# A change to a kernel

A Trainium2 kernel in raw Bass. Each change is traced through the code before it is run; then its result is given, and at the end why.

## The inputs

The reference program's inputs, by name, type and shape:

~~~text
x: float32 [2, 1024, 256]
ctx_1024: float32 [2, 77, 256]
g_xattn: float32 [1]
g_ffn: float32 [1]
L0_xattn_Wq: float32 [256, 256]
L0_xattn_bq: float32 [256]
L0_xattn_Wk: float32 [256, 256]
L0_xattn_bk: float32 [256]
L0_xattn_Wv: float32 [256, 256]
L0_xattn_bv: float32 [256]
L0_ffn_gamma: float32 [256]
L0_ffn_beta: float32 [256]
L0_ffn_router_w: float32 [8, 256]
L0_ffn_W1: float32 [8, 256, 1024]
L0_ffn_W2: float32 [8, 1024, 256]
~~~

## The kernel

This version passes the check below. Parts that the changes do not touch are left out, as marked.

~~~python
from contextlib import ExitStack
import concourse.bass as bass
from concourse import mybir
ALU = mybir.AluOpType
ACT = mybir.ActivationFunctionType
AX = mybir.AxisListType
F32, F16, BF16, I32 = mybir.dt.float32, mybir.dt.float16, mybir.dt.bfloat16, mybir.dt.int32
P = 128
B, S, D = 2, 1024, 256
C = 77
KD = D // P
NT = B * S // P
G = 4
NG = NT // G
E, H = 8, 1024
HC = H // P
CX = C + E
TOP = 2
PAIRS = TOP * NT
GAP = 3
ACT_LANES = 8
TILES = max(GAP * k + min((TOP * B * S + (E - k) * (P - 1)) // P, (E - k) * B * S // P) for k in range(E))
EPS = 1e-5
TEMP = 1.5
BETA = 1.0 / D ** 0.5
FILL = [[0], [1], [2], [], []]
FILL_UPPER = [[0], [1], [2], [], [3]]
ROUTING_UPPER = [4]
LATE_LOWER = [[3], [4], [5], [6], [7], [], [8], [9], [], [10], [11], [], [12], [13], [], [14], [15]]
LATE_UPPER = [[n for n in ns if n not in ROUTING_UPPER + FILL_UPPER[NG]] for ns in LATE_LOWER]
W_SCALE, X_SCALE, H_SCALE = 64.0, 16.0, 16.0
CHUNK = KD * H
NW = 2 * E
AHEAD = 3
PEELED = len(LATE_LOWER)
WARM = [12, 6, 8, 12, 4]
UNUSED = TOP * B * S
SURE = 37
BODY = 6
def gated_attention_moe(nc, x, ctx, g_x, g_f, wq, bq, wk, bk, wv, bv, gamma, beta, router, w1, w2, out):
    with ExitStack() as stack:
        def sb(name, shape, dt=F32):
            return stack.enter_context(nc.sbuf_tensor(name, shape, dt))
        def sem(name):
            return stack.enter_context(nc.semaphore(name))
        u_rows = nc.dram_tensor("u_rows", [B * S, D], F32, kind="Internal").ap()
        z_rows = nc.dram_tensor("z_rows", [B * S + GAP * P, D], F32, kind="Internal").ap()
        w_rows = nc.dram_tensor("w_rows", [UNUSED + GAP * P, 1], F32, kind="Internal").ap()
        ps = stack.enter_context(nc.psum_tensor("ps", [P, 8, 512], F32))
        w = sb("w", [P, AHEAD * CHUNK + NW * 2 * CHUNK], F16)
        w_hi, w_lo = w[:, 0:NW * 2 * CHUNK], w[:, AHEAD * CHUNK:]
        def raw(n):
            return w_lo[:, n * 2 * CHUNK:(n + 1) * 2 * CHUNK].bitcast(F32)
        def half(which, n):
            return which[:, n * 2 * CHUNK:n * 2 * CHUNK + CHUNK]
        never_loaded = w[:, CHUNK:2 * CHUNK].bitcast(F32)
# ... lines 57 to 59 left out
        def view(start, cols, dt=F32):
            return arena[:, start:start + cols].bitcast(dt) if dt != F32 else arena[:, start:start + cols]
        xT = view(1024, KD * 512).rearrange("p (k t) -> p k t", k=KD)
        ub = view(3072, 2 * G * D).rearrange("p (n i d) -> p n i d", n=2, i=G)
        pr = view(5120, 2 * G * C).rearrange("p (n i c) -> p n i c", n=2, i=G)
        pT = view(5760, 512)
        wq_sb = setup[:, 0:512].rearrange("p (k n) -> p k n", k=KD)
        wk_sb = setup[:, 512:1024].rearrange("p (k n) -> p k n", k=KD)
        wv_sb = setup[:, 1024:1536].rearrange("p (k n) -> p k n", k=KD)
        wqT = setup[:, 1536:2048].rearrange("p (m d) -> p m d", m=KD)
        xn = [ap.rearrange("p (i d) -> p i d", i=G) for ap in (view(0, G * D), setup[:, 0:G * D])]
        ctxT = setup[:, 2048:2048 + KD * B * C].rearrange("p (k c) -> p k c", k=KD)
# ... lines 72 to 103 left out
        ident = sb("ident", [P, P])
        before = sb("before", [P, P], BF16)
        ones_b = sb("ones_b", [P, P], BF16)
        ones_f = sb("ones_f", [P, P])
# ... lines 108 to 114 left out
        bv_sb, g_sb = vectors[:, 0:D], vectors[:, D:D + 2]
        s_bias = vectors[:, D + 2:].rearrange("p (b c) -> p b c", b=B)
        tg = sb("tg", [P, 2])
        cols = sb("cols", [P, KD, 12])
        v_sb = sb("v_sb", [P, B * D])
        gk = sb("gk", [P, KD, B, CX])
        rg = sb("rg", [P, KD, E])
        rgc = gk[:, :, 0, C:CX]
        r_bias = sb("r_bias", [P, E])
        vr = sb("vr", [P, B, E])
        vT = setup[:, 1536:1536 + KD * B * C].rearrange("p (k b c) -> p k b c", k=KD, b=B)
        sd1 = sb("sd1", [P, 2, G])
        den = sb("den", [P, G])
        lg_x = sb("lg_x", [P, 2, G, E])
        ident_h = never_loaded[:, 768:768 + P // 2].bitcast(F16)
        stats = sb("stats", [P, G, 6])
        mv = sb("mv", [P, 2, 2, G, 2])
# ... lines 132 to 134 left out
        rstd2 = sb("rstd2", [P, 2, NG, G])
        less_mean = sb("less_mean", [P, NG, G])
        u_bias = sb("u_bias", [P, NG, G])
        res_scale = sb("res_scale", [P, 3, NG, G])
        x_bias = sb("x_bias", [P, 2, G])
        small = sb("small", [P, 4, G])
        lg = sb("lg", [P, G, E])
        top = sb("top", [P, NT, E])
        top_no = sb("top_no", [P, NT, E], mybir.dt.uint32)
        sel = sb("sel", [P, TOP, NT, E])
# ... lines 145 to 148 left out
        ecnt_i = sb("ecnt_i", [P, 2, E], I32)
        slot_w = sb("slot_w", [P, 3])
        etab = sb("etab", [1, TILES + 1], I32)
        smx = sb("smx", [P, 2, NT])
        wts = never_loaded[:, 832:832 + TOP * NT].rearrange("p (k t) -> p k t", k=TOP)
        x_in = [sem(f"x_in{g}") for g in range(NG)]
        rows_in, wq_in, wk_in, wv_in, vectors_in = (sem(n) for n in ("rows_in", "wq_in", "wk_in", "wv_in", "vectors_in"))
        x_biased = sem("x_biased")
        w_in = [sem(f"w_in{n}") for n in range(NW)]
        const_made, const_chain, edge_made, pad_written = (
            sem(n) for n in ("const_made", "const_chain", "edge_made", "pad_written"))
        w_hi_made, w_lo_made = sem("w_hi_made"), sem("w_lo_made")
        setup_pe, setup_copied, vectors_made = sem("setup_pe"), sem("setup_copied"), sem("vectors_made")
        ident_made, gates_made = sem("ident_made"), sem("gates_made")
        stats1, pow1, xn_made = sem("stats1"), sem("pow1"), sem("xn_made")
        x_turned, xT_made = sem("x_turned"), sem("xT_made")
        scored, centred, exped = sem("scored"), sem("centred"), sem("exped")
# ... lines 166 to 169 left out
        rg_summed, rg_centred, u_logits_read = sem("rg_summed"), sem("rg_centred"), sem("u_logits_read")
        logits_done, ranked = sem("logits_done"), sem("ranked")
# ... lines 172 to 191 left out
        N_ROWS, N_VECTORS = 6, 3
        N_CONST = 11
        x_view = x.rearrange("b (p i) d -> b p i d", p=P)
        u_view = u_rows.rearrange("(p t) d -> p t d", p=P)
        def group(ap, g):
            return ap[g // 2, :, G * (g % 2):G * (g % 2) + G, :]
        def weight_source(n):
            e = n // 2
            if n % 2 == 0:
                return w1[e].rearrange("(k p) n -> p k n", p=P)
            return w2[e].rearrange("(c p) n -> p c n", p=P)
        def run_tiles(eng, engine, step, drain, more=None):
            for j in range(SURE):
                step(j, j % BODY, j // 3)
            drain(SURE)
            eng.wait_ge(etab_made, 1)
            with eng.If(tiles_used(engine) > SURE):
                if more:
                    more()
                for j in range(SURE, TILES):
                    step(j, j % BODY, j // 3)
                drain(TILES)
        def tiles_used(engine):
            return nc.values_load(etab[0:1, TILES:TILES + 1], engines=(engine,), min_val=0, max_val=TILES,
                                  skip_runtime_bounds_check_because="a count of tiles, which the shapes bound")
        def late(which, j):
            return which[j] if isinstance(j, int) and j < PEELED else []
# ... lines 219 to 221 left out
            def load_x(g):
                sp.dma_start(xs[:, G * g:G * g + G, :], group(x_view, g)).then_inc(x_in[g], 16)
# ... lines 224 to 229 left out
            def load_weights(n):
                shape = "p (k n) -> p k n"
                sp.dma_start(raw(n).rearrange(shape, k=KD if n % 2 == 0 else HC), weight_source(n)).then_inc(w_in[n], 16)
# ... lines 233 to 254 left out
            def power_x(g):
                pool.wait_ge(stats1, g + 1)
                pool.tensor_tensor(rstd1[:, g % 2], var1[:, g % 2], expo[:], ALU.pow).then_inc(pow1, 1)
                if g >= 2:
                    pool.wait_ge(pow1, g + 1)
                    pool.tensor_tensor(x_bias[:, g % 2], x_bias[:, g % 2], rstd1[:, g % 2], ALU.mult).then_inc(x_biased, 1)
# ... lines 261 to 286 left out
            def numbers(ap, pattern, base, channel):
                pool.iota(ap, pattern=pattern, base=base, channel_multiplier=channel,
                          allow_small_or_imprecise_dtypes=True).then_inc(const_made, 1)
# ... lines 290 to 305 left out
            def gather(j):
                col = min(j, TILES - 1)
                pool.indirect_dma_start(out=ug[:, j % 4], out_offset=None, in_=u_rows,
                                        in_offset=bass.IndirectOffsetOnAxis(ap=src[:, col:col + 1], axis=0)
                                        ).then_inc(gathered[j % 4], 16)
# ... lines 311 to 315 left out
            def weigh(j):
                pool.indirect_dma_start(out=slot_w[:, j % 3:j % 3 + 1], out_offset=None, in_=w_rows,
                                        in_offset=bass.IndirectOffsetOnAxis(ap=pair[:, j:j + 1], axis=0)
                                        ).then_inc(weighed[j % 3], 16)
# ... lines 320 to 327 left out
            def add_rows(j):
                pool.wait_ge(y_out, j + 1)
                for i in range(GAP) if j == GAP else range(j - 1, j) if j > GAP else ():
                    pool.wait_ge(scattered[i % 3], 16 * (i // 3 + 1))
                pool.indirect_dma_start(out=z_rows, out_offset=bass.IndirectOffsetOnAxis(ap=dst[:, j:j + 1], axis=0),
                                        in_=ys[:, j % 3], in_offset=None, compute_op=ALU.add).then_inc(scattered[j % 3], 16)
            def rows_of(j):
                pool.wait_ge(rows_split, j - 3)
                gather(j)
# ... lines 337 to 361 left out
        def _(act):
            def upper(n):
                act.wait_ge(w_in[n], 16)
                if n >= 2:
                    act.wait_ge(w_lo_made, n - 1)
                act.activation(half(w_hi, n), raw(n), ACT.Copy, scale=W_SCALE).then_inc(w_hi_made, 1)
            def copy(to, of):
                act.activation(to, of, ACT.Copy).then_inc(setup_copied, 1)
            def turned_x(g):
                act.wait_ge(x_turned, g + 1)
                for k in range(KD):
                    act.activation(xT[:, k], ps[:, k], ACT.Copy).then_inc(xT_made, 1)
            def load_rows(to, of):
                act.dma_start(to, of).then_inc(rows_in, 16)
# ... lines 376 to 380 left out
            load_rows(rows[4:12], router)
            act.wait_ge(setup_pe, 1)
            copy(cols[:].rearrange("p k n -> p (k n)"), ps[:, 7, 0:24])
            copy(ctxT, ps[:, 6, 0:KD * B * C].rearrange("p (k c) -> p k c", k=KD))
            act.wait_ge(setup_copied, 1)
            for k in range(KD):
                act.activation(rg[:, k], cols[:, k, 4:12], ACT.Copy, scale=cols[:, k, 2:3]).then_inc(setup_copied, 1)
            act.wait_ge(setup_pe, 2)
            copy(wqT, ps[:, 4].rearrange("p (m d) -> p m d", m=KD))
            act.wait_ge(setup_pe, 3)
            for m in range(KD):
                act.activation(kT[:, m], ps[:, 5, m * B * C:(m + 1) * B * C], ACT.Identity,
                               bias=cols[:, m, 1:2]).then_inc(setup_copied, 1)
            turned_x(0)
            act.wait_ge(setup_pe, 4)
            for k in range(KD):
                copy(gk[:, k, :, 0:C], ps[:, 4, k * B * C:(k + 1) * B * C].rearrange("p (b c) -> p b c", b=B))
            act.wait_ge(vectors_made, 1)
            copy(s_bias[0:1, :, 0:C], ps[0:1, 7, 32:32 + B * C].rearrange("p (b c) -> p b c", b=B))
            copy(r_bias[:], ps[:, 7, 200:208])
            def norm_x(g):
                act.wait_ge(x_biased, g - 1)
                act.wait_ge(x_turned, g - 1)
                for i in range(G):
                    ins = act.activation(xn[g % 2][:, i], xs[:, G * g + i], ACT.Identity, bias=x_bias[:, g % 2, i:i + 1],
                                         scale=rstd1[:, g % 2, i:i + 1])
                ins.then_inc(xn_made, 1)
            def norm_u(g):
                act.wait_ge(pow2, g + 1)
                if g >= 2:
                    act.wait_ge(u_written[g - 2], 16)
                for i in range(G):
                    ins = act.activation(ub[:, g % 2, i], xs[:, G * g + i], ACT.Identity, bias=u_bias[:, g, i:i + 1],
                                         scale=rstd2[:, 0, g, i:i + 1])
                ins.then_inc(u_made, 1)
            def store_u(g):
                act.wait_ge(u_made, g + 1)
                act.dma_start(u_view[:, G * g:G * g + G, :], ub[:, g % 2]).then_inc(u_written[g], 16)
            for n in FILL_UPPER[0]:
                upper(n)
            for t in range(NG):
                act.wait_ge(centred, t + 1)
                for i in range(G):
                    ins = act.activation(pr[:, t % 2, i], ps[:, 2, i * CX:i * CX + C], ACT.Exp, scale=BETA,
                                         bias=small[:, 0, i:i + 1], accum_out=den[:, i:i + 1])
                ins.then_inc(exped, 1)
                if t == 0:
                    act.wait_ge(setup_pe, 5)
                    copy(v_sb[0:C], ps[0:C, 3])
                    act.activation(tg[:], ps[:, 5, 400:402], ACT.Tanh).then_inc(gates_made, 1)
                act.wait_ge(p_turned, t + 1)
                act.activation(pT[0:C], ps[0:C, 3], ACT.Copy).then_inc(pT_made, 1)
                if t + 1 < NG:
                    turned_x(t + 1)
                if t == 0:
                    act.wait_ge(setup_pe, 6)
                    copy(vT, ps[:, 6, 0:KD * B * C].rearrange("p (k b c) -> p k b c", k=KD, b=B))
                    act.wait_ge(setup_pe, 7)
                    copy(vr[0:C], ps[0:C, 6, 320:320 + B * E].rearrange("p (b e) -> p b e", b=B))
                if t >= 1:
                    norm_u(t - 1)
                    if t == 1:
                        norm_x(3)
                    for n in FILL_UPPER[t + 1][:1] if t >= 2 else ():
                        upper(n)
                    store_u(t - 1)
                for n in FILL_UPPER[t + 1][t >= 2:]:
                    upper(n)
                if t == 0:
                    norm_x(2)
            def residual(g):
                act.wait_ge(res_coded, 2 * g + 2)
                for t in range(G * g, G * g + G):
                    act.activation(xs[:, t], xs[:, t], ACT.Identity, bias=res_scale[:, 2, g, t % G:t % G + 1],
                                   scale=res_scale[:, 1, g, t % G:t % G + 1]).then_inc(res_made, 1)
            def write_z(part):
                act.wait_ge(res_made, part.stop)
                act.dma_start(z_rows[0:B * S].rearrange("(p t) d -> p t d", p=P)[:, part], xs[:, part]).then_inc(z_written, 16)
            act.wait_ge(gb_spread, 1)
            act.activation(setup[:, 1024:1024 + 2 * D], ps[:, 3], ACT.Copy, scale=X_SCALE).then_inc(gb_made, 1)
            half_nt = slice(0, NT // 2), slice(NT // 2, NT)
            residual(0)
# ... lines 463 to 470 left out
            for k in range(TOP):
                act.wait_ge(at_tile_made, k + 1)
                act.activation(coded[:, k, :, 0], at_tile[:, k], ACT.Copy, scale=choice_lane[:, k:k + 1]).then_inc(lanes_made, 1)
            act.wait_ge(u_written[NG - 1], 16)
            for n in range(PAIRS - ACT_LANES, PAIRS):
                act.activation(lane_off[:, n - PAIRS + ACT_LANES], lane_no[:], ACT.Abs, scale=-1.0,
                               bias=slot[:, 2, n:n + 1]).then_inc(lanes_off, 1)
            act.wait_ge(lanes_off, ACT_LANES)
            act.activation(at_lane[:, PAIRS - ACT_LANES:PAIRS], lane_off, ACT.Relu, scale=-1.0,
                           bias=ones_f[:, 0:1]).then_inc(act_lanes, 1)
            for n in ROUTING_UPPER:
                upper(n)
            act.wait_ge(w_centred, 1)
            act.activation(top[:], top[:], ACT.Exp, scale=1.0 / TEMP).then_inc(w_exped, 1)
            def place(j):
                return nc.values_load(etab[0:1, bass.ds(j, 1)] if not isinstance(j, int) else etab[0:1, j:j + 1],
                                      engines=(mybir.EngineType.Activation,), min_val=0, max_val=(E - 1) * 4 * CHUNK,
                                      skip_runtime_bounds_check_because="the table's entries are clamped to the experts")
            def fetch(j, b):
                if isinstance(j, int):
                    act.wait_ge(w_lo_made, 2 * min(j // GAP, E - 1) + 1)
                at = place(j)
                act.dma_start(w1_here[:, b, 0], w_hi[:, bass.ds(at, CHUNK)]).then_inc(w1_in[b], 16)
                act.dma_start(w1_here[:, b, 1], w_lo[:, bass.ds(at, CHUNK)]).then_inc(w1_in[b], 16)
            def turned_rows(j):
                act.wait_ge(uT_ready, j + 1)
                act.activation(xT_halves[:, j % 3], turned_halves, ACT.Copy).then_inc(x_ready, 1)
# ... lines 498 to 522 left out
            def drain(n):
                pass
            def more():
                for j in (SURE, SURE + 1):
                    fetch(j, j % 2)
            run_tiles(act, mybir.EngineType.Activation, step, drain, more)
        @block.vector
        def _(dve):
            steps = [0]
            def link(ins):
                steps[0] += 1
                ins.then_inc(dve_step, 1)
                dve.wait_ge(dve_step, steps[0])
            def lower(n):
                dve.wait_ge(w_hi_made, n + 1)
                dve.scalar_tensor_tensor(out=half(w_lo, n), in0=raw(n), scalar=W_SCALE, in1=half(w_hi, n),
                                         op0=ALU.mult, op1=ALU.subtract).then_inc(w_lo_made, 1)
            def moments(g, which):
                for i in range(G):
                    ins = dve.bn_stats(stats[:, i], xs[:, G * g + i])
                link(ins)
                for i in range(G):
                    ins = dve.bn_aggr(mv[:, which, g % 2, i], stats[:, i])
                link(ins)
            def variance_x(g):
                dve.wait_ge(x_in[g], 16)
                moments(g, 0)
                dve.tensor_scalar(x_bias[:, g % 2], mv[:, 0, g % 2, :, 0], -1.0, None, ALU.mult)
                dve.tensor_scalar(var1[:, g % 2], mv[:, 0, g % 2, :, 1], EPS, None, ALU.add).then_inc(stats1, 1)
            def norm_x(g):
                if g == 1:
                    dve.wait_ge(setup_pe, 3)
                dve.wait_ge(pow1, g + 1)
                for i in range(G):
                    ins = dve.tensor_scalar(xn[g % 2][:, i], xs[:, G * g + i], mv[:, 0, g % 2, i, 0:1],
                                            rstd1[:, g % 2, i:i + 1], ALU.subtract, ALU.mult)
                ins.then_inc(xn_made, 1)
            def spread_x(g):
                dve.wait_ge(pow1, g + 1)
                link(dve.tensor_tensor(sd1[:, g % 2], var1[:, g % 2], rstd1[:, g % 2], ALU.mult))
            def centre(g):
                dve.wait_ge(scored, g + 1)
                scores = ps[:, 2, 0:G * CX].rearrange("p (i c) -> p i c", i=G)
                if g >= 2:
                    spread_x(g)
                link(dve.tensor_reduce(small[:, 1], scores[:, :, 0:C], AX.X, ALU.max))
                link(dve.tensor_tensor(lg_x[:, g % 2], scores[:, :, C:CX], sd1[:, g % 2].unsqueeze(2).to_broadcast([P, G, E]),
                                       ALU.mult))
                dve.tensor_scalar(small[:, 0], small[:, 1], -BETA, None, ALU.mult).then_inc(centred, 1)
            def attend(g):
                dve.wait_ge(exped, g + 1)
                link(dve.reciprocal(small[:, 2], den[:]))
                if g == 0:
                    dve.wait_ge(gates_made, 1)
                link(dve.tensor_scalar(small[:, 3], small[:, 2], tg[:, 0:1], None, ALU.mult))
                dve.wait_ge(attended, g + 1)
                for i in range(G):
                    row = xs[:, G * g + i]
                    ins = dve.scalar_tensor_tensor(out=row, in0=ps[:, 4 + i // 2, D * (i % 2):D * (i % 2) + D],
                                                   scalar=small[:, 3, i:i + 1], in1=row, op0=ALU.mult, op1=ALU.add)
                ins.then_inc(x2_made, 1)
                dve.wait_ge(x2_made, g + 1)
                moments(g, 1)
                mean, var = mv[:, 1, g % 2, :, 0], mv[:, 1, g % 2, :, 1]
                dve.tensor_scalar(var2[:, 0, g], var, 1.0 + EPS, EPS * EPS, ALU.mult, ALU.add)
                dve.tensor_scalar(less_mean[:, g], mean, -1.0, None, ALU.mult)
                dve.tensor_scalar(var2[:, 1, g], var, EPS, None, ALU.add).then_inc(stats2, 1)
            def logits(g):
                dve.wait_ge(logits_done, g + 1)
                dve.tensor_tensor(lg[:], ps[:, 6 + g % 2, 0:G * E].rearrange("p (i e) -> p i e", i=G),
                                  small[:, 3].unsqueeze(2).to_broadcast([P, G, E]), ALU.mult).then_inc(u_logits_read, 1)
                dve.wait_ge(u_logits_read, g + 1)
                link(dve.tensor_tensor(lg[:], lg[:], lg_x[:, g % 2], ALU.add))
                dve.wait_ge(pow2, g + 1)
                link(dve.tensor_tensor(lg[:], lg[:], rstd2[:, 0, g].unsqueeze(2).to_broadcast([P, G, E]), ALU.mult))
                link(dve.tensor_tensor(lg[:], lg[:], r_bias[:].unsqueeze(1).to_broadcast([P, G, E]), ALU.add))
            def choose(g):
                own = slice(G * g, G * g + G)
                for i in range(G):
                    ins = dve.max(top[:, G * g + i], lg[:, i])
                link(ins)
                for i in range(G):
                    ins = dve.max_index(top_no[:, G * g + i], top[:, G * g + i], lg[:, i])
                link(ins)
                for k in range(TOP):
                    ins = dve.tensor_tensor(sel[:, k, own], expert_no[:],
                                            top_no[:, own, k:k + 1].to_broadcast([P, G, E]), ALU.is_equal)
                link(ins)
                dve.tensor_tensor(sel_sum[:, G * E * g:G * E * (g + 1)].rearrange("p (i e) -> p i e", i=G),
                                  sel[:, 0, own], sel[:, 1, own], ALU.add).then_inc(ranked, 1)
            dve.wait_ge(ident_made, 1)
            dve.tensor_copy(ident_h, ident[:]).then_inc(ident_h_made, 1)
            variance_x(0)
            norm_x(0)
# ... lines 617 to 623 left out
            for g in (0, 1):
                spread_x(g)
            variance_x(2)
            for t in range(NG):
                centre(t)
                if t == 1:
                    variance_x(3)
                for n in FILL[t]:
                    lower(n)
                if t == 2:
                    dve.wait_ge(const_made, N_CONST)
                if t >= 2:
                    choose(t - 2)
                if t >= 1:
                    logits(t - 1)
                attend(t)
            choose(NG - 2)
            logits(NG - 1)
            choose(NG - 1)
            dve.wait_ge(u_written[NG - 2], 16)
# ... lines 644 to 674 left out
            link(dve.scalar_tensor_tensor(out=pair, in0=dstf[:, 1], scalar=float(-NT), in1=dstf[:, 0],
                                          op0=ALU.add, op1=ALU.add))
            dve.tensor_scalar(src, pair, B * S - 1, None, ALU.bitwise_and).then_inc(index_made, 1)
            link(dve.tensor_scalar(slot_i2, pair, 12, 11, ALU.arith_shift_right, ALU.arith_shift_left))
            dve.wait_ge(index_made, 1)
            dve.tensor_tensor(dst, src, slot_i2, ALU.add).then_inc(dst_made, 1)
            dve.tensor_tensor(ecmp, tile_no[0:1].unsqueeze(2).to_broadcast([1, TILES, E]),
                              ecnt[0:1, 2].unsqueeze(1).to_broadcast([1, TILES, E]), ALU.is_ge).then_inc(dve_step, 1)
            steps[0] += 1
            dve.wait_ge(dve_step, steps[0])
# ... lines 685 to 698 left out
            def split_rows(j):
                dve.wait_ge(gathered[j % 4], 16 * (j // 4 + 1))
                dve.tensor_tensor(xg, ug[:, j % 4], g_row, ALU.mult).then_inc(xg_made, 1)
                dve.wait_ge(xg_made, j + 1)
                dve.tensor_tensor(xf, xg, b_row, ALU.add).then_inc(xf_made, 1)
                dve.wait_ge(xf_made, j + 1)
                if j > 1:
                    dve.wait_ge(uT_ready, j - 1)
                dve.tensor_copy(halves[:, j % 2, 0], xf).then_inc(xh_made, 1)
                dve.wait_ge(xh_made, j + 1)
                dve.tensor_tensor(halves[:, j % 2, 1], xf, halves[:, j % 2, 0], ALU.subtract).then_inc(rows_split, 1)
            def evacuate(j, s, turn):
                dve.wait_ge(y_ready, j + 1)
                if not isinstance(turn, int) or turn > 0:
                    dve.wait_ge(scattered[s], turn * 16)
                dve.wait_ge(weighed[s], turn * 16 + 16)
                dve.tensor_scalar(ys[:, s], ps[:, 7, 0:D], slot_w[:, s:s + 1], None, ALU.mult).then_inc(y_out, 1)
            def lower_hidden(j, s):
                for half in range(2):
                    part = slice(512 * half, 512 * half + 512)
                    dve.wait_ge(hh_made, j * 2 + (half + 1))
                    dve.scalar_tensor_tensor(out=hl[:, s, part], in0=ps[:, 2 + half], scalar=H_SCALE, in1=hh[:, s, part],
                                             op0=ALU.mult, op1=ALU.subtract).then_inc(split_done, 1)
            def step(j, phase, turn):
                s = phase % 3
                if 1 < j < SURE or j > SURE + 1:
                    evacuate(j - 2, (s + 1) % 3, turn - (s < 2))
                split_rows(j + 2)
                for n in late(LATE_LOWER, j)[:1]:
                    lower(n)
                lower_hidden(j, s)
                for n in late(LATE_LOWER, j)[1:]:
                    lower(n)
# ... lines 732 to 734 left out
            def drain(n):
                evacuate(n - 2, (n - 2) % 3, (n - 2) // 3)
                evacuate(n - 1, (n - 1) % 3, (n - 1) // 3)
            run_tiles(dve, mybir.EngineType.DVE, step, drain)
        @block.tensor
        def _(pe):
            def keep_warm(times, bank):
                for _ in range(times):
                    pe.matmul(ps[:, bank].rearrange("p (n q) -> p n q", n=4), ones_b[:],
                              ones_b[:].unsqueeze(1).to_broadcast([P, 4, P]), start=True, stop=True)
# ... lines 745 to 750 left out
            for k in range(KD):
                for b in range(B):
                    n = (k * B + b) * C
                    ins = pe.transpose(ps[:, 6, n:n + C], ctx_sb[0:C, b, k * P:(k + 1) * P], ident[0:C, 0:C])
            ins.then_inc(setup_pe, 1)
            pe.wait_ge(wq_in, 16)
            for m in range(KD):
                for k in range(KD):
                    ins = pe.transpose(ps[:, 4, (m * KD + k) * P:(m * KD + k + 1) * P], wq_sb[:, k, m * P:(m + 1) * P], ident[:])
            ins.then_inc(setup_pe, 1)
            pe.wait_ge(wk_in, 16)
            pe.wait_ge(setup_copied, 2)
            for m in range(KD):
                for k in range(KD):
                    ins = pe.matmul(ps[:, 5, m * B * C:(m + 1) * B * C], wk_sb[:, k, m * P:(m + 1) * P], ctxT[:, k],
                                    start=(k == 0), stop=(k == KD - 1))
            ins.then_inc(setup_pe, 1)
            pe.wait_ge(const_made, 2)
            pe.wait_ge(setup_copied, 4)
            for k in range(KD):
                ins = pe.matmul(ps[:, 2, 0:E], ones_f[:], rg[:, k], start=(k == 0), stop=(k == KD - 1))
            ins.then_inc(rg_summed, 1)
            def turn_x(g):
                pe.wait_ge(xn_made, g + 1)
                for i in range(G):
                    for k in range(KD):
                        ins = pe.transpose(ps[:, k, i * P:(i + 1) * P], xn[g % 2][:, i, k * P:(k + 1) * P], ident[:])
                ins.then_inc(x_turned, 1)
            def score(g):
                if g >= 1:
                    pe.wait_ge(exped, g)
                b = g // 2
                pe.matmul(ps[:, 2, 0:G * CX].rearrange("p (i c) -> p i c", i=G), ones_f[:],
                          s_bias[:, b].unsqueeze(1).to_broadcast([P, G, CX]), start=True, stop=False)
                pe.wait_ge(xT_made, KD * (g + 1))
                for i in range(G):
                    for k in range(KD):
                        ins = pe.matmul(ps[:, 2, i * CX:(i + 1) * CX], xT[:, k, i * P:(i + 1) * P],
                                        gk[:, k, b], start=False, stop=(i == G - 1 and k == KD - 1))
                ins.then_inc(scored, 1)
            def turn_p(g):
                pe.wait_ge(exped, g + 1)
                for i in range(G):
                    ins = pe.transpose(ps[0:C, 3, i * P:(i + 1) * P], pr[:, g % 2, i], ident[:])
                ins.then_inc(p_turned, 1)
            def attend(g):
                pe.wait_ge(pT_made, g + 1)
                if g >= 1:
                    pe.wait_ge(x2_made, g)
                for i in range(G):
                    ins = pe.matmul(ps[:, 4 + i // 2, D * (i % 2):D * (i % 2) + D], pT[0:C, i * P:(i + 1) * P],
                                    v_sb[0:C, (g // 2) * D:(g // 2 + 1) * D], start=True, stop=True)
                ins.then_inc(attended, 1)
            def turn_v():
                for k in range(KD):
                    for b in range(B):
                        n = (k * B + b) * C
                        ins = pe.transpose(ps[:, 6, n:n + C], v_sb[0:C, b * D + k * P:b * D + (k + 1) * P], ident[0:C, 0:C])
                ins.then_inc(setup_pe, 1)
            def route_v():
                pe.wait_ge(setup_copied, 13)
                for b in range(B):
                    for k in range(KD):
                        ins = pe.matmul(ps[0:C, 6, 320 + b * E:320 + (b + 1) * E], vT[:, k, b], rgc[:, k],
                                        start=(k == 0), stop=(k == KD - 1))
                ins.then_inc(setup_pe, 1)
            def route(g):
                if g >= 2:
                    pe.wait_ge(u_logits_read, g - 1)
                for i in range(G):
                    ins = pe.matmul(ps[:, 6 + g % 2, i * E:(i + 1) * E], pT[0:C, i * P:(i + 1) * P], vr[0:C, g // 2], start=True, stop=True)
                ins.then_inc(logits_done, 1)
            turn_x(0)
            pe.wait_ge(setup_copied, 7)
            for k in range(KD):
                for m in range(KD):
# ... lines 827 to 831 left out
            for m in range(KD):
                ins = pe.matmul(ps[0:1, 7, 32:32 + B * C], cols[:, m, 0:1], kT[:, m], start=(m == 0), stop=(m == KD - 1))
            ins.then_inc(setup_pe, 1)
            pe.wait_ge(rg_centred, 1)
            pe.wait_ge(setup_copied, 10)
            score(0)
            pe.wait_ge(wv_in, 16)
            pe.wait_ge(vectors_in, 16 * N_VECTORS)
            for b in range(B):
                for k in range(KD):
                    pe.matmul(ps[0:C, 3, b * D:(b + 1) * D], ctxT[:, k, b * C:(b + 1) * C], wv_sb[:, k],
                              start=(k == 0), stop=False)
                pe.matmul(ps[0:C, 3, b * D:(b + 1) * D], ones_f[:, 0:C], bv_sb, start=False, stop=True)
            pe.matmul(ps[:, 5, 400:402], ones_f[:], g_sb, start=True, stop=True).then_inc(setup_pe, 1)
            pe.wait_ge(setup_copied, 12)
            pe.wait_ge(gates_made, 1)
            for t in range(NG):
                keep_warm(WARM[1], 0)
                turn_p(t)
                if t == 0:
                    turn_v()
                if t + 1 < NG:
                    turn_x(t + 1)
                attend(t)
                if t == 0:
                    route_v()
                if t > 0:
                    route(t)
                if t + 1 < NG:
                    score(t + 1)
                if t == 0:
                    pe.wait_ge(setup_copied, 14)
                    route(t)
            for n in range(2):
                ins = pe.matmul(ps[:, 3, n * D:(n + 1) * D], ident[0:12, 2 + n:3 + n].to_broadcast([12, P]), rows[0:12, :],
                                start=True, stop=True)
            ins.then_inc(gb_spread, 1)
            keep_warm(WARM[2], 0)
            def count(t):
                later = NT - t
                ins = pe.matmul(ps[:, 1, (t + 1) * E:(NT + 1) * E].rearrange("p (t e) -> p t e", e=E), ones_b[:],
                                sel_sum[:, t * E:(t + 1) * E].unsqueeze(1).to_broadcast([P, later, E]),
                                start=False, stop=(t == NT - 1))
                return ins
            def rank(t, n):
                pe.matmul(ps[:, 1, t * E:(t + n) * E], before[:], sel_sum[:, t * E:(t + n) * E], start=False, stop=False)
# ... lines 878 to 901 left out
            def turn_rows(j, s, turn):
                pe.wait_ge(rows_split, j + 1)
                if j > 0:
                    pe.wait_ge(x_ready, j)
                for c in range(2):
                    for k in range(KD):
                        ins = pe.transpose(turned_halves[:, c, k], halves[:, j % 2, c, k * P:(k + 1) * P], ident_h)
                ins.then_inc(uT_ready, 1)
# ... lines 910 to 943 left out
            def j_of(j):
                return j if isinstance(j, int) else None
            def place(j):
                return nc.values_load(etab[0:1, bass.ds(j, 1)] if not isinstance(j, int) else etab[0:1, j:j + 1],
                                      engines=(mybir.EngineType.PE,), min_val=0, max_val=(E - 1) * 4 * CHUNK,
                                      skip_runtime_bounds_check_because="the table's entries are clamped to the experts")
# ... lines 950 to 952 left out
                def turn_next():
                    turn_rows(j + 1, (s + 1) % 3, turn + (s == 2))
# ... lines 955 to 967 left out
            def drain(n):
                back(n - 1, (n - 1) % 3, place(n - 1))
            run_tiles(pe, mybir.EngineType.PE, step, drain)
_INS = ["x", "ctx_1024", "g_xattn", "g_ffn", "L0_xattn_Wq", "L0_xattn_bq", "L0_xattn_Wk", "L0_xattn_bk",
        "L0_xattn_Wv", "L0_xattn_bv", "L0_ffn_gamma", "L0_ffn_beta", "L0_ffn_router_w", "L0_ffn_W1", "L0_ffn_W2"]
def kernel(**inputs):
# ... lines 974 to 979 left out
    for name in _INS:
        a = _np.ascontiguousarray(inputs[name])
        arrays[f"in_{name}"] = a
        args.append(nc.dram_tensor(f"in_{name}", a.shape, _mybir.dt.from_np(a.dtype), kind="ExternalInput").ap())
    out = nc.dram_tensor("out_0", (B, S, D), F32, kind="ExternalOutput").ap()
# ... lines 985 to 988 left out
~~~

## The check

Each version is built for the chip and then run in the instruction-level simulator with its race detector on. The run must end, and the outputs must be finite and agree with the reference within bounds. A version can fail by a data race, a semaphore race, a deadlock, NaN or inf, wrong values, a read of memory that it has not written, or a refusal by the build. The simulator fills memory that was never written with NaN and refuses most reads of bytes that still belong to an earlier tile.

## Change 1, to the kernel above

~~~diff
--- before.py
+++ after.py
@@ -23,17 +23,17 @@
 EPS = 1e-5
 TEMP = 1.5
 BETA = 1.0 / D ** 0.5
-FILL = [[0], [1], [2], [], []]
-FILL_UPPER = [[0], [1], [2], [], [3]]
+FILL = [[], [1], [2], [], []]
+FILL_UPPER = [[1], [2], [], [3], []]
 ROUTING_UPPER = [4]
 LATE_LOWER = [[3], [4], [5], [6], [7], [], [8], [9], [], [10], [11], [], [12], [13], [], [14], [15]]
-LATE_UPPER = [[n for n in ns if n not in ROUTING_UPPER + FILL_UPPER[NG]] for ns in LATE_LOWER]
+LATE_UPPER = [[n for n in ns if n not in ROUTING_UPPER + FILL_UPPER[NG - 1]] for ns in LATE_LOWER]
 W_SCALE, X_SCALE, H_SCALE = 64.0, 16.0, 16.0
 CHUNK = KD * H
 NW = 2 * E
 AHEAD = 3
 PEELED = len(LATE_LOWER)
-WARM = [12, 6, 8, 12, 4]
+WARM = [12, 2, 8, 12, 4]
 UNUSED = TOP * B * S
 SURE = 37
 BODY = 6
@@ -124,8 +124,11 @@
         vr = sb("vr", [P, B, E])
         vT = setup[:, 1536:1536 + KD * B * C].rearrange("p (k b c) -> p k b c", k=KD, b=B)
         sd1 = sb("sd1", [P, 2, G])
-        den = sb("den", [P, G])
-        lg_x = sb("lg_x", [P, 2, G, E])
+        den = sb("den", [P, 2, G])
+        gate = sb("gate", [P, 2, G])
+        def score_bank(g):
+            return ps[:, 2 + 4 * (g % 2), 0:G * CX].rearrange("p (i c) -> p i c", i=G)
+        lg_x = sb("lg_x", [P, 3, G, E])
         ident_h = never_loaded[:, 768:768 + P // 2].bitcast(F16)
         stats = sb("stats", [P, G, 6])
         mv = sb("mv", [P, 2, 2, G, 2])
@@ -416,38 +419,43 @@
             def store_u(g):
                 act.wait_ge(u_made, g + 1)
                 act.dma_start(u_view[:, G * g:G * g + G, :], ub[:, g % 2]).then_inc(u_written[g], 16)
-            for n in FILL_UPPER[0]:
-                upper(n)
+            def exponentials(g):
+                act.wait_ge(centred, g + 1)
+                for i in range(G):
+                    ins = act.activation(pr[:, g % 2, i], score_bank(g)[:, i, 0:C], ACT.Exp, scale=BETA,
+                                         bias=small[:, 0, i:i + 1], accum_out=den[:, g % 2, i:i + 1])
+                ins.then_inc(exped, 1)
+            upper(0)
+            exponentials(0)
+            turned_x(1)
+            act.wait_ge(setup_pe, 5)
+            copy(v_sb[0:C, 0:D], ps[0:C, 4, 0:D])
+            act.activation(tg[:], ps[:, 5, 400:402], ACT.Tanh).then_inc(gates_made, 1)
             for t in range(NG):
-                act.wait_ge(centred, t + 1)
-                for i in range(G):
-                    ins = act.activation(pr[:, t % 2, i], ps[:, 2, i * CX:i * CX + C], ACT.Exp, scale=BETA,
-                                         bias=small[:, 0, i:i + 1], accum_out=den[:, i:i + 1])
-                ins.then_inc(exped, 1)
-                if t == 0:
-                    act.wait_ge(setup_pe, 5)
-                    copy(v_sb[0:C], ps[0:C, 3])
-                    act.activation(tg[:], ps[:, 5, 400:402], ACT.Tanh).then_inc(gates_made, 1)
                 act.wait_ge(p_turned, t + 1)
                 act.activation(pT[0:C], ps[0:C, 3], ACT.Copy).then_inc(pT_made, 1)
+                if t + 2 < NG:
+                    norm_x(t + 2)
                 if t + 1 < NG:
-                    turned_x(t + 1)
+                    exponentials(t + 1)
                 if t == 0:
                     act.wait_ge(setup_pe, 6)
-                    copy(vT, ps[:, 6, 0:KD * B * C].rearrange("p (k b c) -> p k b c", k=KD, b=B))
+                    copy(v_sb[0:C, D:2 * D], ps[0:C, 3, 0:D])
+                if t + 2 < NG:
+                    turned_x(t + 2)
+                if t == 0:
                     act.wait_ge(setup_pe, 7)
-                    copy(vr[0:C], ps[0:C, 6, 320:320 + B * E].rearrange("p (b e) -> p b e", b=B))
+                    copy(vT, ps[:, 7, 0:KD * B * C].rearrange("p (k b c) -> p k b c", k=KD, b=B))
+                if t == 1:
+                    act.wait_ge(setup_pe, 8)
+                    copy(vr[0:C], ps[0:C, 7, 320:320 + B * E].rearrange("p (b e) -> p b e", b=B))
+                for n in FILL_UPPER[t][:1] if t == 3 else ():
+                    upper(n)
                 if t >= 1:
                     norm_u(t - 1)
-                    if t == 1:
-                        norm_x(3)
-                    for n in FILL_UPPER[t + 1][:1] if t >= 2 else ():
-                        upper(n)
                     store_u(t - 1)
-                for n in FILL_UPPER[t + 1][t >= 2:]:
+                for n in FILL_UPPER[t] if t < 3 else ():
                     upper(n)
-                if t == 0:
-                    norm_x(2)
             def residual(g):
                 act.wait_ge(res_coded, 2 * g + 2)
                 for t in range(G * g, G * g + G):
@@ -562,24 +570,24 @@
                 link(dve.tensor_tensor(sd1[:, g % 2], var1[:, g % 2], rstd1[:, g % 2], ALU.mult))
             def centre(g):
                 dve.wait_ge(scored, g + 1)
-                scores = ps[:, 2, 0:G * CX].rearrange("p (i c) -> p i c", i=G)
+                scores = score_bank(g)
                 if g >= 2:
                     spread_x(g)
                 link(dve.tensor_reduce(small[:, 1], scores[:, :, 0:C], AX.X, ALU.max))
-                link(dve.tensor_tensor(lg_x[:, g % 2], scores[:, :, C:CX], sd1[:, g % 2].unsqueeze(2).to_broadcast([P, G, E]),
+                link(dve.tensor_tensor(lg_x[:, g % 3], scores[:, :, C:CX], sd1[:, g % 2].unsqueeze(2).to_broadcast([P, G, E]),
                                        ALU.mult))
                 dve.tensor_scalar(small[:, 0], small[:, 1], -BETA, None, ALU.mult).then_inc(centred, 1)
             def attend(g):
                 dve.wait_ge(exped, g + 1)
-                link(dve.reciprocal(small[:, 2], den[:]))
+                link(dve.reciprocal(small[:, 2], den[:, g % 2]))
                 if g == 0:
                     dve.wait_ge(gates_made, 1)
-                link(dve.tensor_scalar(small[:, 3], small[:, 2], tg[:, 0:1], None, ALU.mult))
+                link(dve.tensor_scalar(gate[:, g % 2], small[:, 2], tg[:, 0:1], None, ALU.mult))
                 dve.wait_ge(attended, g + 1)
                 for i in range(G):
                     row = xs[:, G * g + i]
                     ins = dve.scalar_tensor_tensor(out=row, in0=ps[:, 4 + i // 2, D * (i % 2):D * (i % 2) + D],
-                                                   scalar=small[:, 3, i:i + 1], in1=row, op0=ALU.mult, op1=ALU.add)
+                                                   scalar=gate[:, g % 2, i:i + 1], in1=row, op0=ALU.mult, op1=ALU.add)
                 ins.then_inc(x2_made, 1)
                 dve.wait_ge(x2_made, g + 1)
                 moments(g, 1)
@@ -589,10 +597,10 @@
                 dve.tensor_scalar(var2[:, 1, g], var, EPS, None, ALU.add).then_inc(stats2, 1)
             def logits(g):
                 dve.wait_ge(logits_done, g + 1)
-                dve.tensor_tensor(lg[:], ps[:, 6 + g % 2, 0:G * E].rearrange("p (i e) -> p i e", i=G),
-                                  small[:, 3].unsqueeze(2).to_broadcast([P, G, E]), ALU.mult).then_inc(u_logits_read, 1)
+                dve.tensor_tensor(lg[:], ps[:, 7, G * E * (g % 2):G * E * (g % 2 + 1)].rearrange("p (i e) -> p i e", i=G),
+                                  gate[:, g % 2].unsqueeze(2).to_broadcast([P, G, E]), ALU.mult).then_inc(u_logits_read, 1)
                 dve.wait_ge(u_logits_read, g + 1)
-                link(dve.tensor_tensor(lg[:], lg[:], lg_x[:, g % 2], ALU.add))
+                link(dve.tensor_tensor(lg[:], lg[:], lg_x[:, g % 3], ALU.add))
                 dve.wait_ge(pow2, g + 1)
                 link(dve.tensor_tensor(lg[:], lg[:], rstd2[:, 0, g].unsqueeze(2).to_broadcast([P, G, E]), ALU.mult))
                 link(dve.tensor_tensor(lg[:], lg[:], r_bias[:].unsqueeze(1).to_broadcast([P, G, E]), ALU.add))
@@ -624,20 +632,20 @@
             for g in (0, 1):
                 spread_x(g)
             variance_x(2)
+            centre(0)
+            lower(0)
+            variance_x(3)
             for t in range(NG):
-                centre(t)
+                if t + 1 < NG:
+                    centre(t + 1)
+                attend(t)
                 if t == 1:
-                    variance_x(3)
+                    dve.wait_ge(const_made, N_CONST)
+                if t >= 1:
+                    logits(t - 1)
+                    choose(t - 1)
                 for n in FILL[t]:
                     lower(n)
-                if t == 2:
-                    dve.wait_ge(const_made, N_CONST)
-                if t >= 2:
-                    choose(t - 2)
-                if t >= 1:
-                    logits(t - 1)
-                attend(t)
-            choose(NG - 2)
             logits(NG - 1)
             choose(NG - 1)
             dve.wait_ge(u_written[NG - 2], 16)
@@ -777,15 +785,14 @@
                         ins = pe.transpose(ps[:, k, i * P:(i + 1) * P], xn[g % 2][:, i, k * P:(k + 1) * P], ident[:])
                 ins.then_inc(x_turned, 1)
             def score(g):
-                if g >= 1:
-                    pe.wait_ge(exped, g)
+                if g >= 2:
+                    pe.wait_ge(exped, g - 1)
                 b = g // 2
-                pe.matmul(ps[:, 2, 0:G * CX].rearrange("p (i c) -> p i c", i=G), ones_f[:],
-                          s_bias[:, b].unsqueeze(1).to_broadcast([P, G, CX]), start=True, stop=False)
+                pe.matmul(score_bank(g), ones_f[:], s_bias[:, b].unsqueeze(1).to_broadcast([P, G, CX]), start=True, stop=False)
                 pe.wait_ge(xT_made, KD * (g + 1))
                 for i in range(G):
                     for k in range(KD):
-                        ins = pe.matmul(ps[:, 2, i * CX:(i + 1) * CX], xT[:, k, i * P:(i + 1) * P],
+                        ins = pe.matmul(score_bank(g)[:, i], xT[:, k, i * P:(i + 1) * P],
                                         gk[:, k, b], start=False, stop=(i == G - 1 and k == KD - 1))
                 ins.then_inc(scored, 1)
             def turn_p(g):
@@ -805,20 +812,20 @@
                 for k in range(KD):
                     for b in range(B):
                         n = (k * B + b) * C
-                        ins = pe.transpose(ps[:, 6, n:n + C], v_sb[0:C, b * D + k * P:b * D + (k + 1) * P], ident[0:C, 0:C])
+                        ins = pe.transpose(ps[:, 7, n:n + C], v_sb[0:C, b * D + k * P:b * D + (k + 1) * P], ident[0:C, 0:C])
                 ins.then_inc(setup_pe, 1)
             def route_v():
-                pe.wait_ge(setup_copied, 13)
+                pe.wait_ge(setup_copied, 14)
                 for b in range(B):
                     for k in range(KD):
-                        ins = pe.matmul(ps[0:C, 6, 320 + b * E:320 + (b + 1) * E], vT[:, k, b], rgc[:, k],
+                        ins = pe.matmul(ps[0:C, 7, 320 + b * E:320 + (b + 1) * E], vT[:, k, b], rgc[:, k],
                                         start=(k == 0), stop=(k == KD - 1))
                 ins.then_inc(setup_pe, 1)
             def route(g):
                 if g >= 2:
                     pe.wait_ge(u_logits_read, g - 1)
                 for i in range(G):
-                    ins = pe.matmul(ps[:, 6 + g % 2, i * E:(i + 1) * E], pT[0:C, i * P:(i + 1) * P], vr[0:C, g // 2], start=True, stop=True)
+                    ins = pe.matmul(ps[:, 7, G * E * (g % 2) + i * E:G * E * (g % 2) + (i + 1) * E], pT[0:C, i * P:(i + 1) * P], vr[0:C, g // 2], start=True, stop=True)
                 ins.then_inc(logits_done, 1)
             turn_x(0)
             pe.wait_ge(setup_copied, 7)
@@ -835,32 +842,37 @@
             pe.wait_ge(rg_centred, 1)
             pe.wait_ge(setup_copied, 10)
             score(0)
+            turn_x(1)
             pe.wait_ge(wv_in, 16)
             pe.wait_ge(vectors_in, 16 * N_VECTORS)
-            for b in range(B):
+            def values(b, bank):
                 for k in range(KD):
-                    pe.matmul(ps[0:C, 3, b * D:(b + 1) * D], ctxT[:, k, b * C:(b + 1) * C], wv_sb[:, k],
-                              start=(k == 0), stop=False)
-                pe.matmul(ps[0:C, 3, b * D:(b + 1) * D], ones_f[:, 0:C], bv_sb, start=False, stop=True)
+                    pe.matmul(ps[0:C, bank, 0:D], ctxT[:, k, b * C:(b + 1) * C], wv_sb[:, k], start=(k == 0), stop=False)
+                return pe.matmul(ps[0:C, bank, 0:D], ones_f[:, 0:C], bv_sb, start=False, stop=True)
+            values(0, 4)
             pe.matmul(ps[:, 5, 400:402], ones_f[:], g_sb, start=True, stop=True).then_inc(setup_pe, 1)
-            pe.wait_ge(setup_copied, 12)
-            pe.wait_ge(gates_made, 1)
             for t in range(NG):
-                keep_warm(WARM[1], 0)
+                keep_warm(WARM[1], 2 + 4 * ((t + 1) % 2))
                 turn_p(t)
-                if t == 0:
-                    turn_v()
-                if t + 1 < NG:
-                    turn_x(t + 1)
-                attend(t)
-                if t == 0:
-                    route_v()
-                if t > 0:
-                    route(t)
                 if t + 1 < NG:
                     score(t + 1)
                 if t == 0:
-                    pe.wait_ge(setup_copied, 14)
+                    pe.wait_ge(setup_copied, 12)
+                    pe.wait_ge(gates_made, 1)
+                if t == 1:
+                    route_v()
+                attend(t)
+                if t == 0:
+                    values(1, 3).then_inc(setup_pe, 1)
+                if t + 2 < NG:
+                    turn_x(t + 2)
+                if t == 0:
+                    pe.wait_ge(setup_copied, 13)
+                    turn_v()
+                if t == 1:
+                    pe.wait_ge(setup_copied, 15)
+                    route(0)
+                if t >= 1:
                     route(t)
             for n in range(2):
                 ins = pe.matmul(ps[:, 3, n * D:(n + 1) * D], ident[0:12, 2 + n:3 + n].to_broadcast([12, P]), rows[0:12, :],
~~~

### Trace

1. Hunks in order.
 - Constants: `FILL`, `FILL_UPPER`, `LATE_UPPER`, `WARM[1]` 6 to 2.
 - Buffers: `den` gets 2 slots, `gate` [P,2,G] is new, `lg_x` gets 3 slots, and `score_bank(g)` is bank 2 or 6.
 - ACT loop: new `exponentials`. `v_sb` is copied in two parts (banks 4, 3), `vT` and `vr` move to bank 7, and `norm_x` and `turned_x` run for t+2.
 - DVE: `gate` replaces `small[:, 3]`, logits read bank 7 for both parities, and `centre(t + 1)` precedes `attend(t)`.
 - PE: `score` alternates banks. `turn_v`, `route_v` and `route` all use bank 7, `values(b, bank)` is new, and the loop is reordered with `route(0)` at t=1.

2. Are the setup counts still consistent?
 - Earlier ACT copies give setup_copied 11: cols 1, ctxT 2, rg 4, wqT 5, kT 7, gk 9, s_bias 10, r_bias 11.
 - Then `v_sb` first half is 12, second half 13, `vT` 14, `vr` 15.
 - PE waits 12 before `attend(0)`, 13 before `turn_v`, 14 in `route_v`, 15 before `route(0)`.
 - setup_pe: `g_sb` 5, `values(1, 3)` 6, `turn_v` 7, `route_v` 8. ACT waits for exactly these. The counts agree.

3. Can the new order deadlock?
 - t=0: `turn_p(0)` needs exped 1, `score(1)` needs xT_made 4 from `turned_x(1)`, and `attend(0)` needs pT_made 1. `turn_x(2)` needs xn_made 3 from ACT `norm_x(2)`, which ACT reaches right after pT.
 - ACT `exponentials(1)` needs centred 2. DVE reaches `centre(1)` after `lower(0)` (w_hi_made 1 from `upper(0)`) and `variance_x(3)`.
 - t=1: `score(2)` needs xT_made 6, made at the end of ACT t=0. `turn_x(3)` needs `norm_x(3)`, which precedes `turned_x(3)` and the wait for setup_pe 8.
 - t=3 has no `turned_x`. Every needed increment lies earlier on its own queue. The Pool order is partly left out; printed producers stats1 and stats2 do not come later than the consumers need. No cycle appears.

4. Do the scores survive their shared storage?
 - `centre(1)` rewrites `small[:, 0]`, which `exponentials(0)` reads. `scored` 2 follows `turn_p(0)`, which waited for exped 1, so this is ordered; g=2 and g=3 follow likewise.
 - Bank 2 takes `keep_warm` at t=1, after `turn_p(0)` saw exped 1, and bank 6 at t=2 after exped 2. The DVE reads of the bank precede centred, hence exped.
 - `den` slot 0 is rewritten by `exponentials(2)` after centred 3, which DVE issues after `attend(0)`.
 - `lg_x` slot 0 is rewritten by `centre(3)` at DVE t=2, after `logits(0)` at t=1. `gate` slot 0 is rewritten by `attend(2)` after `logits(0)`. These close.

5. Values and weights.
 - `values(0, 4)` follows setup_copied 10, which covers the `gk` reads of bank 4. `attend(0)` overwrites bank 4 after 12 and gates_made.
 - `values(1, 3)` follows pT_made 1. `turn_p(1)` rewrites bank 3 after 13.
 - `upper(2)` waits w_lo_made 1 from `lower(0)`; `upper(3)` waits 2 from `lower(1)` at DVE t=1. The fills hold.

6. Is bank 7 safe for its setup uses? `turn_v` comes after 13, past the `r_bias` copy (11). `route_v` comes after the `vT` copy (14), `route(0)` after the `vr` copy (15). Each ACT read has ended before the next PE write.

7. Is bank 7 safe between `route` and `logits`?
 - The old line put group g in `ps[:, 6 + g % 2, ...]`, so consecutive groups had separate banks. The new line puts both in `ps[:, 7, G * E * (g % 2) ...]`: columns 0–31 and 32–63 of one bank.
 - PE at t=1 runs `route(0)`, whose last matmul raises logits_done to 1, then at once `route(1)`.
 - `route` waits only `if g >= 2: pe.wait_ge(u_logits_read, g - 1)`, so `route(1)` waits for nothing.
 - DVE at t=1 runs `logits(0)`: `dve.wait_ge(logits_done, g + 1)` passes at 1, and it reads bank 7 columns 0–31 on all 128 partitions.
 - Nothing orders the four `route(1)` matmuls into bank 7 against that read. `attended` 2, which DVE waited on earlier, precedes both routes and does not help.
 - The columns differ, but the Trainium skill's PSUM page states that a TensorE write and a VectorE read of one bank and quadrant collide even at disjoint columns, and that the hardware does not arbitrate.

8. Does the pattern recur? `route(2)` at PE t=2 waits u_logits_read 1, i.e. `logits(0)` only. `logits(1)` reads columns 32–63 at DVE t=2 after `attend(2)`, needing logits_done 2, already reached at t=1. So `route(2)` writes and `logits(1)` reads bank 7 unordered. `route(3)` waits for u_logits_read 2, while `logits(2)` is unordered with it. The two-group spacing of the wait matched two banks and does not match one.

9. Does `route(0)` still see its own probabilities?
 - `pT = view(5760, 512)` is a single buffer. `attend(1)` waits pT_made 2, so pT then holds group 1.
 - PE at t=1 issues `attend(1)` and only afterwards `route(0)`, which reads `pT[0:C, i * P:(i + 1) * P]`.
 - So group 0's logits are formed from group 1's exponentials, scaled by `gate` slot 0. The router logits of 512 tokens are finite but wrong on every schedule, likely changing expert choices or weights. The old code ran `route(0)` at t=0, before pT was rewritten.

10. Weighing. Two faults stand. The bank 7 conflict is an absent ordering, repeated for three pairs of groups, and would be met by the race detector during the run. The stale pT in `route(0)` is certain, but shows only when outputs are compared, so it comes second unless the detector counts only accesses that overlap in simulated time and none do. The forecast is a race: `route(g + 1)` writing PSUM bank 7 against `logits(g)` reading it, with wrong values as the next possibility.

Verdict before the run: it fails with a data race (chance of passing: 3 in 100).

### Result

The version failed with a data race.

~~~text
PsumBankConflict: PSUM bank conflict (core 0): DVE READ(ps) and the earlier PE WRITE(ps) both use PSUM bank 7, partitions 0-31, and nothing orders them: the earlier instruction is PE instruction #138 and engine DVE is only synchronized with PE instructions through #134.
Prior Instruction I-3915 :  PE Matmult out=[dt.float32@ps_set+3640:[[4096, 128], [1, 8]]] in=[dt.float32@vr_set:[[16, 77], [1, 8]], dt.float32@arena_set+6144:[[7168, 77], [1, 128]]] start_tensor_calc=True stop_tensor_calc=True tile_size=(128, 128) tile_position=(0, 0)  update:S[logits_done]++1
Current Instruction I-2607 : DVE TensorTensor wait:S[logits_done]>=1 out=[dt.float32@lg_set:[[32, 128], [1, 32]]] in=[dt.float32@ps_set+3584:[[4096, 128], [1, 32]], dt.float32@gate_set:[[8, 128], [1, 4], [0, 8]]] op=AluOpType.mult  update:S[u_logits_read]++1
~~~

## Trying a fix

Steps 7, 8 and 9 found both faults. The message shows `route(1)`'s first matmul at offset 3640, bank 7 column 56 as printed, against `logits(0)` at 3584; DVE is synchronized only through #134, `route(0)`. `route(g)` needs `u_logits_read` g. Separately, `route(0)` must read `pT` before `turn_p(1)`.

~~~diff
--- before.py
+++ after.py
@@ -447,5 +447,5 @@
                     act.wait_ge(setup_pe, 7)
                     copy(vT, ps[:, 7, 0:KD * B * C].rearrange("p (k b c) -> p k b c", k=KD, b=B))
-                if t == 1:
+                if t == 0:
                     act.wait_ge(setup_pe, 8)
                     copy(vr[0:C], ps[0:C, 7, 320:320 + B * E].rearrange("p (b e) -> p b e", b=B))
@@ -823,6 +823,6 @@
                 ins.then_inc(setup_pe, 1)
             def route(g):
-                if g >= 2:
-                    pe.wait_ge(u_logits_read, g - 1)
+                if g >= 1:
+                    pe.wait_ge(u_logits_read, g)
                 for i in range(G):
                     ins = pe.matmul(ps[:, 7, G * E * (g % 2) + i * E:G * E * (g % 2) + (i + 1) * E], pT[0:C, i * P:(i + 1) * P], vr[0:C, g // 2], start=True, stop=True)
@@ -860,6 +860,4 @@
                     pe.wait_ge(setup_copied, 12)
                     pe.wait_ge(gates_made, 1)
-                if t == 1:
-                    route_v()
                 attend(t)
                 if t == 0:
@@ -870,5 +868,5 @@
                     pe.wait_ge(setup_copied, 13)
                     turn_v()
-                if t == 1:
+                    route_v()
                     pe.wait_ge(setup_copied, 15)
                     route(0)
~~~

Each `route` after the first now follows the previous `logits` read, which needs only work PE issued earlier, so no cycle appears. Moving `route_v`, the `vr` copy and `route(0)` to t=0 uses group 0's `pT` and keeps counts `setup_pe` 8 and `setup_copied` 14 and 15. The alternating score banks stay. The remaining risk is a second conflict hidden by the early stop, in left-out Pool or routing lines; success is likelier. Chance of passing: 82 in 100.

The patched version passed the check.

The run confirms that the two mends together pass, though neither was tested alone and the patched version was not run on a chip. The patch cures the bank conflict, and the code shows the stale `pT` gone. It gives up the deferral of `route_v`, the `vr` copy and `route(0)` to t=1, and a route's overlap with the previous group's `logits` read. In the cause, "`route(1)`'s first matmul" is false: column 56 is 32 + 3·8, its last, i=3.

## Why change 1 failed

The deciding rule is the check's bank conflict and the Trainium skill's PSUM page: accesses by two engines to one bank and quadrant need an order, whatever columns they use. Before the change, `ps[:, 6 + g % 2, ...]` gave neighbouring groups two banks, which matched a wait two groups back.

On the chip, overlapping TensorE writes and VectorE reads of one bank and quadrant collide even at disjoint columns: an error is raised and reads mostly return wrong data. A chip is exposed too, whenever the two overlap.

The second fault, found from the code, falls under another rule: a reader of a single buffer has to be issued before the step that lets the next group overwrite it. In the first kernel `route(0)` ran at t=0, ahead of `turn_p(1)`, whose completion ACT awaits before it rewrites `pT`.

The trace in hindsight. The forecast was right. Step 7 decided it and names the message's pair.

Step 3, "made at the end of ACT t=0", is false: `turned_x(2)` comes before the `vT` copy and `upper(1)` in that trip; its ordering conclusion holds. Step 3 also rested partly on left-out Pool lines.

Recounted and correct: setup_copied 11 to 15, setup_pe 5 to 8, and step 8's further pairs (`route(2)`/`logits(1)`, `route(3)`/`logits(2)`), which the failing run did not reach.

Step 9's stale `pT` in `route(0)` is real by the code; its effect on outputs was not run. The patched version lacks it: `route(t)` runs in trip t, before `turn_p(t + 1)` lets ACT rewrite `pT`.

To carry over. When outputs that alternated between two PSUM banks are packed into one, recount the waits by bank rather than by column: a wait that lags two groups no longer orders the next group's matmul against the previous group's VectorE read. When a matmul is moved to a later trip, check that its single-buffered operand still holds the earlier group.
